# A change to a kernel

A Trainium2 kernel in raw Bass. Each change is traced through the code before it is run; then its result is given, and at the end why.

## The inputs

From the reference program:

~~~python
kernel_name = 'mk_seq_preln_d4_jaxref_r8_9cc96e'
~~~

The reference program's inputs, by name, type and shape:

~~~text
L0_attn_x: float32 [1, 1024, 256]
L0_attn_qn_g: float32 [256]
L0_attn_qn_b: float32 [256]
L0_attn_kvn_g: float32 [256]
L0_attn_kvn_b: float32 [256]
L0_attn_Wq: float32 [256, 256]
L0_attn_bq: float32 [256]
L0_attn_Wkv: float32 [256, 512]
L0_attn_bkv: float32 [512]
L0_attn_Wo: float32 [256, 256]
L0_attn_bo: float32 [256]
L0_attn_ln_g: float32 [16]
L0_attn_ln_b: float32 [16]
L0_ffn_W1: float32 [1024, 256]
L0_ffn_W2: float32 [256, 1024]
L0_ffn_W3: float32 [1024, 256]
L1_attn_WQ_w: float32 [256, 256]
L1_attn_WQ_b: float32 [256]
L1_attn_WK_w: float32 [256, 256]
L1_attn_WK_b: float32 [256]
L1_attn_WV_w: float32 [256, 256]
L1_attn_WV_b: float32 [256]
L1_attn_WO_w: float32 [256, 256]
L1_attn_WO_b: float32 [256]
L1_ffn_w_gate: float32 [256, 1024]
L1_ffn_w_up: float32 [256, 1024]
L1_ffn_w_down: float32 [1024, 256]
L2_attn_W: float32 [512, 256]
L2_attn_b: float32 [512]
L2_ffn_gate_w: float32 [256, 8]
L2_ffn_w_gate_up: float32 [8, 256, 1024]
L2_ffn_w_down: float32 [8, 512, 256]
L2_ffn_shared_gate_up: float32 [256, 1024]
L2_ffn_shared_down: float32 [512, 256]
L3_attn_wq: float32 [256, 256]
L3_attn_wk: float32 [256, 256]
L3_attn_wv: float32 [256, 256]
L3_attn_wo: float32 [256, 256]
L3_ffn_w_gate_up: float32 [2048, 256]
L3_ffn_w_proj: float32 [256, 1024]
~~~

## The kernel

This version passes the check below. Parts that the changes do not touch are left out, as marked.

~~~python
from contextlib import ExitStack
import numpy as np
import concourse.bass as bass
from concourse import mybir
P = 128
N = 1024
D = 256
T = N // P
KD = D // P
H = 1024
HEADS = 16
HD = D // HEADS
GROUPS = 4
GH = HEADS // GROUPS
# ... lines 15 to 17 left out
CH = 512
NC = N // CH
E = 8
# ... lines 21 to 26 left out
AX = mybir.AxisListType
class Chain:
    def __init__(self, eng, sem):
        self.eng, self.sem, self.n, self.base = eng, sem, 0, 0
# ... lines 31 to 36 left out
SPLIT = ((0, 0), (0, 1), (1, 0))
# ... lines 38 to 46 left out
def sem(nc, own, name):
    own.append(nc.alloc_semaphore(name=name))
    return own[-1]
waiting_to_be_freed = []
def stage(work):
    def run(nc, ctx, *args, **kw):
        own = []
# ... lines 54 to 61 left out
def norm_stage(nc, ctx, m, tag, rotary_norm=None, parts=False, side_work=None, loads=(), ident_ready=None,
               scales_ready=None, second_half=None, keep=None):
    done, stats, std_ready = (sem(nc, ctx, tag + x) for x in ("_done", "_stats", "_std"))
# ... lines 65 to 69 left out
    with ExitStack() as tmp:
        def sb(name, shape, dt=F32):
            return tmp.enter_context(nc.sbuf_tensor(tag + name, shape, dt))
# ... lines 73 to 80 left out
        ps = tmp.enter_context(nc.psum_tensor(tag + "ps", [P, 8, CH], F32))
        block = tmp.enter_context(nc.Block())
# ... lines 83 to 145 left out
        def _(act):
            act.activation(warm[:], m.eps5[:], ACT.Sqrt, bias=m.eps5[:])
            for r in range(rounds):
                a = m.x if r == 0 else xn
                for i in range(PAIRS + 1):
# ... lines 151 to 154 left out
                    if i > 0:
                        t = 2 * i - 1
                        act.wait_ge(shift_ready, r * PAIRS + i)
                        act.activation(xn[:, t, :], a[:, t, :], ACT.Identity, bias=shift[:, i - 1:i],
                                       scale=rstd[:, t:t + 1]).then_inc(xn_a, 1)
# ... lines 160 to 202 left out
def rotary_stage(nc, own, m, w, w_ready, xq, xk, bias, z):
# ... lines 204 to 208 left out
    with ExitStack() as tmp:
        def sb(name, shape, dt=F32):
            return tmp.enter_context(nc.sbuf_tensor("rot" + name, shape, dt))
        raw = sb("raw", [P, T, NH2, HD])
# ... lines 213 to 217 left out
        ps = tmp.enter_context(nc.psum_tensor("rotps", [P, T, CH], F32))
        block = tmp.enter_context(nc.Block())
# ... lines 220 to 225 left out
        def wide(a, c):
            return stat(a, c).unsqueeze(2).to_broadcast([P, CT * NH2, HD])
# ... lines 228 to 311 left out
def read_stack(sp, m, g, w):
    for slot, part in enumerate(PARTS_OF[w]):
        src = m.scratch[w, part, g * GH * HD:(g + 1) * GH * HD, :].rearrange("(h d) n -> d h n", d=HD)
# ... lines 315 to 317 left out
def split_stage(nc, own, m, tag, v_all, xs, ws, v_bias, w_ready, bias, scale=None, z=None):
# ... lines 319 to 321 left out
    with ExitStack() as tmp:
        parts = m.parts.rearrange("p (w f i n) -> p w f i n", w=2, f=KD, i=3)
        whole, rest = (tmp.enter_context(nc.sbuf_tensor(tag + n, [P, 2, CH], F32)) for n in ("whole", "rest"))
        ps = tmp.enter_context(nc.psum_tensor(tag + "ps", [P, len(UNITS), CH], F32))
        block = tmp.enter_context(nc.Block())
# ... lines 327 to 349 left out
        def _(act):
# ... lines 351 to 353 left out
            for u, (f, w, c) in enumerate(UNITS):
# ... lines 355 to 357 left out
                act.activation(whole[:, u % 2, :], ps[:, u, :], ACT.Identity, bias=bias[:, w, f:f + 1],
                               scale=1.0 if scale is None else scale[:, w, f:f + 1]).then_inc(whole_s, 1)
# ... lines 360 to 381 left out
        def _(sp):
            def write(n):
                f, w = n // 2, n % 2
                sp.wait_ge(low, (n + 1) * NC)
                dst = m.scratch[w, :, f * P:f * P + P, :].rearrange("i p n -> p i n")
# ... lines 387 to 416 left out
def attention_stage(nc, ctx, m, tag, v_all, oT):
# ... lines 418 to 428 left out
    with ExitStack() as tmp:
        def sb(name, shape, dt=F32):
            return tmp.enter_context(nc.sbuf_tensor(tag + name, shape, dt))
        def pb(name, shape, dt=F32):
            return tmp.enter_context(nc.psum_tensor(tag + name, shape, dt))
# ... lines 434 to 443 left out
        block = tmp.enter_context(nc.Block())
# ... lines 445 to 448 left out
        def _(pe):
# ... lines 450 to 463 left out
            def scores(g, u, first, last):
# ... lines 465 to 473 left out
                lo = max(qc * CH, kt * P)
# ... lines 475 to 477 left out
            def values(g, s, first):
                qc, kt = STEPS[s]
                lo = max(qc * CH, kt * P)
# ... lines 481 to 599 left out
def out_stage(nc, ctx, m, tag, w, w_ready, bias, oT=None, att=None, turned=None):
    names = ("_tr1", "_norm", "_tr2", "_aT", "_mm", "_res", "_rz", "_had_mm", "_had_b", "_had_v", "_biased")
    tr1, norm, tr2, aT_s, mm, res, rzs, had_mm, had_b, had_v, biased = (sem(nc, ctx, tag + x) for x in names)
    with ExitStack() as tmp:
        def sb(name, shape, dt=F32):
            return tmp.enter_context(nc.sbuf_tensor(tag + name, shape, dt))
# ... lines 606 to 614 left out
        block = tmp.enter_context(nc.Block())
# ... lines 616 to 656 left out
        def _(act):
            if turned is not None:
                for i in range(4):
                    act.wait_ge(had_mm, i + 1)
                    act.activation(b1[:, 2 * i:2 * i + 2, :], ps_h[:, i % 2], ACT.Copy, scale=1.0 / 32).then_inc(had_b, 1)
            for t in range(T):
# ... lines 663 to 665 left out
                act.activation(aT[:, t % 2, :], ps2[:, t % 2, 0:D], ACT.Copy).then_inc(aT_s, 1)
        @block.vector
        def _(dve):
            def normalise(t):
# ... lines 670 to 675 left out
                dve.tensor_tensor(a_tm[:, t % 2, :].rearrange("p (h d) -> p h d", d=HD), heads[:, :, 0:HD],
                                  rz[:, t % 2, :, :].to_broadcast([P, HEADS, HD]), ALU.mult).then_inc(norm, 1)
# ... lines 678 to 684 left out
            def butterflies(level):
# ... lines 686 to 693 left out
                dve.tensor_tensor(bv[:, :, 1, :], av[:, :, 0, :], av[:, :, 1, :], ALU.subtract).then_inc(had_v, 1)
# ... lines 695 to 697 left out
                if turned is not None and i in (2, 4, 6):
                    butterflies(i // 2 - 1)
                if i >= 2:
                    add(i - 2)
BS = 128
NB = 23
# ... lines 704 to 721 stand in the diff
    back = [sem(nc, own, tag + "_back%d" % i) for i in range(PAIRS)]
    gu_raw, dn_raw = raws
    xn = m.xn
    with ExitStack() as tmp:
# ... lines 726 to 735 stand in the diff
        one = sb("one", [P, 2, T, E])
        where = sb("where", [P, 2, T, E])
        sel = sb("sel", [P, T, E], BF16)
        top = sb("top", [P, 2, T, 1])
        ix, lead, odds, total = (sb(n, [P, T, 1]) for n in ("ix", "lead", "odds", "total"))
        over = sb("over", [P, E, T])
        blocks_of, ends, starts = (sb(n, [P, E]) for n in ("blocks_of", "ends", "starts"))
        past = sb("past", [P, NB, E])
        ids_f = sb("ids_f", [P, NB])
        ids_i = sb("ids_i", [P, NB], mybir.dt.int32)
        slot_f = sb("slot_f", [P, 2, T])
        slot_i = sb("slot_i", [P, 2, T], mybir.dt.int32)
        ps = tmp.enter_context(nc.psum_tensor(tag + "ps", [P, 8, CH], F32))
        ps_o = ps[:, 4:6, :].rearrange("p b (t d) -> p (b t) d", d=D)
# ... lines 750 to 752 left out
        block = tmp.enter_context(nc.Block())
        index = m.index.unsqueeze(1).to_broadcast([P, T, E])
        @block.tensor
        def _(pe):
# ... lines 757 to 763 left out
            def count():
# ... lines 765 to 767 left out
                pe.matmul(ps_rank, m.before[:], sel[:], start=True, stop=False, skip_group_check=True)
                for t in range(T - 1):
                    later = sel[:, t, :].unsqueeze(1).to_broadcast([P, T - 1 - t, E])
                    ins = pe.matmul(ps_rank[:, t + 1:T, :], m.all_ones[:], later, start=False, stop=(t == T - 2),
                                    skip_group_check=True)
                ins.then_inc(ranks, 1)
# ... lines 774 to 798 stand in the diff
            def turn_h(u):
                b = UNITS[u][1]
                pe.wait_ge(hs, u + 1)
                if b < 2:
                    pe.wait_ge(added, NC)
# ... lines 804 to 815 stand in the diff
                ins.then_inc(yd, 1)
            def shared_down(u):
                _, c, f = UNITS[u]
                pe.wait_ge(hs, u + 1)
# ... lines 820 to 826 stand in the diff
            def find_expert(b):
                if b == 0:
                    pe.wait_ge(ids, 1)
                expert[b] = pe.value_load(ids_i[0:1, b:b + 1], min_val=0, max_val=E - 1)
            expert = {}
            router_products()
            pe.wait_ge(*sh_ready)
            for u, (kind, a, f) in enumerate(UNITS):
                if u == B0:
# ... lines 836 to 843 left out
                if u > 0:
                    if UNITS[u - 1][0] == "shared":
                        shared_down(u - 1)
                    else:
                        turn_h(u - 1)
                if u >= B0 + 2:
                    down(u - 2 - B0)
            turn_h(LAST - 1)
            down(NB - 2)
# ... lines 853 to 862 stand in the diff
                    act.wait_ge(yd, b - 1)
                act.activation(hT[:, b % 2].rearrange("p f n -> p (f n)"), ps[:, 4 + b % 2, :], ACT.Copy).then_inc(he, 1)
# ... lines 865 to 882 stand in the diff
            def wide(a):
                return a[:].to_broadcast([P, T, E])
            def choose(i, rows):
                peak, mask = top[:, i], one[:, i]
                c.step(dve.tensor_reduce(peak[:, :, 0], rows, AX.X, ALU.max))
                if i == 1:
                    dve.tensor_tensor(lead[:], top[:, 1], top[:, 0], ALU.subtract).then_inc(ex, 1)
                c.step(dve.tensor_tensor(eq[:], rows, peak.to_broadcast([P, T, E]), ALU.is_ge))
                c.step(dve.tensor_tensor(eq[:], eq[:], index, ALU.mult))
                c.step(dve.tensor_reduce(ix[:, :, 0], eq[:], AX.X, ALU.min))
                c.step(dve.tensor_tensor(mask, index, wide(ix), ALU.is_equal))
            def choices():
# ... lines 895 to 902 left out
                dve.tensor_copy(xn[:, 0, :, WEIGHT:WEIGHT + 1], top[:, 0]).then_inc(slots, 1)
                dve.tensor_tensor(xn[:, 1, :, WEIGHT:WEIGHT + 1], odds[:], top[:, 0], ALU.mult).then_inc(slots, 1)
            def places():
# ... lines 906 to 916 left out
                c.step(dve.tensor_tensor(past[:], m.steps[:, T + E:T + E + NB].unsqueeze(2).to_broadcast([P, NB, E]),
                                         ends[:].unsqueeze(1).to_broadcast([P, NB, E]), ALU.is_ge))
                c.step(dve.tensor_reduce(ids_f[:], past[:], AX.X, ALU.add))
                dve.tensor_scalar(ids_i[:], ids_f[:], float(E - 1), None, ALU.min).then_inc(ids, 1)
            def add_shared(half):
                dve.wait_ge(used, FT * (half + 1))
                for t in range(TC):
# ... lines 924 to 955 stand in the diff
                for i in range(2):
                    if i == 1:
                        dve.wait_ge(sums, q + 1)
                    tiles = slice(2 * q, 2 * q + 2)
                    ins = dve.tensor_tensor(m.x[:, tiles, :], y_back[:, i, tiles, :], m.x[:, tiles, :], ALU.add)
                    if i == 0:
# ... lines 962 to 974 stand in the diff
            for q in range(PAIRS):
                tiles = slice(2 * q, 2 * q + 2)
                for i in range(2):
                    sp.dma_start(y_back[:, i, tiles, :], by_tile[:, i, tiles, :]).then_inc(back[q], 16)
        @block.gpsimd
        def _(pool):
            pool.wait_ge(*zeroed)
            pool.wait_ge(copied, 1)
            pool.wait_ge(slots, 4)
            for t in range(T):
                for i in range(2):
                    pool.indirect_dma_start(xs[:, :], bass.IndirectOffsetOnAxis(ap=slot_i[:, i, t:t + 1], axis=0),
                                            xn[:, i, t, :], None).then_inc(placed, 16)
            for b in range(NB):
                pool.wait_ge(ye, b + 1)
                dest = x_in[:, b % XS, DEST:DEST + 1].bitcast(mybir.dt.int32)
                pool.indirect_dma_start(ys[:, :], bass.IndirectOffsetOnAxis(ap=dest, axis=0), y[:, b % YS, :], None)\
                    .then_inc(sent[b % YS], 16)
@stage
def ffn_stage(nc, ctx, m, tag, ft, raw, parts, ready, sets=1, scale=None, sums=False, loads=None, side_work=None, routed=False,
              out=None, ternary=None):
    names = ("_gu", "_sg", "_h", "_hp", "_down", "_added", "_sq", "_acc", "_sum", "_rms", "_inv", "_hi", "_whi", "_wlo")
    gu, sgs, hs, hp, down, added, sqs, acc_s, sum_s, rms, inv, hi, whi, wlo = (sem(nc, ctx, tag + x) for x in names)
    U = NC * ft
    W = ft * P
    TC = CH // P
    OB = 1 if sums else 2
    combos = SPLIT if raw else EXACT
    LAG = 2
    HS = 2
    with ExitStack() as tmp:
        def sb(name, shape, dt=F32):
            return tmp.enter_context(nc.sbuf_tensor(tag + name, shape, dt))
        router = Router(nc, ctx, tmp, m, scale, tag + "router") if routed else None
        sg = sb("sg", [P, 2, CH])
# ... lines 1010 to 1016 left out
        ps_o = tmp.enter_context(nc.psum_tensor(tag + "ps_o", [P, OB, TC, D], F32))
        ps_q = tmp.enter_context(nc.psum_tensor(tag + "ps_q", [P, CH], F32)) if sums else None
        block = tmp.enter_context(nc.Block())
        def piece(a, f):
# ... lines 1021 to 1087 left out
        def _(act):
# ... lines 1089 to 1121 left out
            def root(c):
                act.wait_ge(sum_s, c + 1)
                act.activation(rt[:, c, :], ps_q[:, c * TC:(c + 1) * TC], ACT.Sqrt, bias=m.epsf[:],
                               scale=1.0 / H).then_inc(rms, 1)
# ... lines 1126 to 1130 left out
        def _(dve):
# ... lines 1132 to 1139 left out
            def add(base, p, c):
# ... lines 1141 to 1145 left out
                for t in range(TC):
                    xt = m.x[:, c * TC + t, :]
# ... lines 1148 to 1209 left out
        if out is not None:
            @block.sync
            def _(sp):
                for c in range(NC):
                    sp.wait_ge(added, c + 1)
                    dst = out[0][c * CH:c * CH + CH, :].rearrange("(t p) d -> p t d", p=P)
# ... lines 1216 to 1222 left out
def sparse_ffn_stage(nc, ctx, m, tag, raw, parts, ready):
    names = ("_gu", "_sg", "_h", "_cast", "_keep", "_down", "_added", "_abs", "_cmp", "_cnt", "_whi", "_wlo", "_sel")
    gu, sgs, hs, cast, keep, down, added, abss, cmps, cnt_s, whi, wlo, sel = (sem(nc, ctx, tag + x) for x in names)
    TC = CH // P
    NB = H // P // 4
    NU = NC * NB
    with ExitStack() as tmp:
        def sb(name, shape, dt=F32):
            return tmp.enter_context(nc.sbuf_tensor(tag + name, shape, dt))
        sg = sb("sg", [P, 2, CH])
# ... lines 1233 to 1239 left out
        ps_o = tmp.enter_context(nc.psum_tensor(tag + "ps_o", [P, 2, TC, D], F32))
        block = tmp.enter_context(nc.Block())
        PAIRS = {(0, 1): 0, (0, 2): 1, (1, 2): 3, (0, 3): 2, (1, 3): 4, (2, 3): 5}
        def piece(a, f):
# ... lines 1244 to 1281 left out
        def _(act):
# ... lines 1283 to 1288 left out
            def magnitude(n):
                act.wait_ge(hs, n + 1)
                if n >= 4:
                    act.wait_ge(cmps, n // 4)
                act.activation(ab[:, n % 4, :], h[:, n // 4 % 2, n % 4, :], ACT.Abs).then_inc(abss, 1)
# ... lines 1294 to 1313 left out
        def _(dve):
# ... lines 1315 to 1321 left out
            def add(c):
                dve.wait_ge(down, (c + 1) * NB)
                for t in range(TC):
                    xt = m.x[:, c * TC + t, :]
# ... lines 1326 to 1361 left out
            for b in range(NU):
                for j, work in enumerate((compare, count, select, low_part)):
                    n = b * 4 + j
                    dve.wait_ge(sgs, n + 1)
                    if j == 0 and b >= 2:
                        dve.wait_ge(keep, 4 * b - 4)
                    dve.tensor_tensor(h[:, b % 2, j, :], sg[:, n % 2, :], ps_u[:, n % 2, :], ALU.mult).then_inc(hs, 1)
# ... lines 1369 to 1383 left out
def recurrence_stage(nc, ctx, m, w, loads):
    mm, ga, sc, tr = (sem(nc, ctx, "rec_" + n) for n in ("mm", "ga", "sc", "tr"))
    with ExitStack() as tmp:
        gv = tmp.enter_context(nc.sbuf_tensor("rec_gv", [P, 4, N], F32))
        hid = tmp.enter_context(nc.sbuf_tensor("rec_hid", [P, KD, N], F32))
        ps = tmp.enter_context(nc.psum_tensor("rec_ps", [P, 8, CH], F32))
        block = tmp.enter_context(nc.Block())
# ... lines 1391 to 1414 left out
        def _(sp):
            for dst, src, s in loads:
                sp.dma_start(dst, src).then_inc(s, 16)
        @block.vector
        def _(dve):
            for k in range(KD):
                dve.wait_ge(ga, 4 * k + 4)
                dve.tensor_tensor_scan(hid[:, k, :], gv[:, k, :], gv[:, 2 + k, :], 0.0, ALU.mult, ALU.add)\
                   .then_inc(sc, 1)
            for k in range(KD):
                for half in range(2):
                    dve.wait_ge(tr, 2 * k + half + 1)
                    xt = m.x[:, 4 * half:4 * half + 4, k * P:k * P + P]
                    dve.tensor_tensor(xt, ps[:, 2 * k + half, :].rearrange("p (t d) -> p t d", t=4), xt, ALU.add)
@stage
# ... lines 1430 to 1436 stand in the diff
        s, mx, pr = (sb(n, [P, T, HEADS]) for n in ("s", "mx", "pr"))
        ps = tmp.enter_context(nc.psum_tensor("one_qkv", [P, RING, 2, CH], F32))
        ps_b = tmp.enter_context(nc.psum_tensor("one_blocks", [P, 2, N], BF16))
        block = tmp.enter_context(nc.Block())
        def bank(n):
            dst = blocks[n][1]
            i = ps_b[:, n % 2, :]
            if len(dst.shape) == 4:
# ... lines 1445 to 1449 left out
        def _(pe):
            pe.wait_ge(*w_ready)
            for t in range(T):
                if t >= RING:
                    pe.wait_ge(used, t - RING + 1)
# ... lines 1455 to 1467 left out
        def _(act):
            for i in range(T + 1):
                if i < T:
                    act.wait_ge(mm, i + 1)
                    act.activation(att[:, i, :], ps[:, i % RING, 0, D:2 * D], ACT.Copy).then_inc(k_copied, 1)
                if i > 0:
                    t = i - 1
                    act.wait_ge(ready, t + 1)
                    act.activation(pr[:, t, :], s[:, t, :], ACT.Exp, scale=HD ** -0.5).then_inc(ex, 1)
                    if t < len(blocks):
                        act.wait_ge(turned, t + 1)
                        act.activation(blocks[t][1], bank(t), ACT.Copy).then_inc(copied, 1)
        @block.vector
        def _(dve):
            c = Chain(dve, chain)
            def scores(t):
# ... lines 1484 to 1487 left out
                dve.tensor_tensor(s[:, t, :], s[:, t, :], mx[:, t, :], ALU.subtract).then_inc(ready, 1)
            def weigh(t):
                dve.wait_ge(ex, t + 1)
                c.step(dve.tensor_reduce(s[:, t, :], pr[:, t, :].unsqueeze(2), AX.X, ALU.add))
                c.step(dve.reciprocal(s[:, t, :], s[:, t, :]))
                c.step(dve.tensor_tensor(pr[:, t, :], pr[:, t, :], s[:, t, :], ALU.mult))
                dve.tensor_tensor(heads(att[:, t, :]), heads(ps[:, t % RING, 1, 0:D]),
                                  pr[:, t, :].unsqueeze(2).to_broadcast([P, HEADS, HD]), ALU.mult).then_inc(used, 1)
            for t in range(T + 1):
                if t < T:
                    scores(t)
# ... lines 1499 to 1554 stand in the diff
        m = Mem()
        def sb(name, shape, dt=F32, stack=ctx):
            return stack.enter_context(nc.sbuf_tensor(name, shape, dt))
        m.x = sb("x", [P, T, D])
        m.ident = sb("ident", [P, P])
        m.identb = sb("identb", [P, P], BF16)
        m.above = sb("above", [P, P], BF16)
# ... lines 1562 to 1566 left out
        index = sb("index", [P, E])
        xs = nc.dram_tensor("slots_in", [NB * BS, ROW], F32, kind="Internal").ap()
        ys = nc.dram_tensor("rows_out", [2 * N + NB * BS, D], F32, kind="Internal").ap()
        m.index = index[:]
        m.gate_w = sb("gate_w", [P, KD, E])
        m.l2b = sb("l2b", [P, 4])
        s = {n: ctx.enter_context(nc.semaphore("load_" + n)) for n in
             ("x", "x_rest", "consts", "l0", "wa0", "a", "l1", "wa1", "a1", "wa2", "b", "zeroed", "experts", "wa3", "raw", "out")}
        made = {n: ctx.enter_context(nc.semaphore("made_" + n)) for n in ("wp1", "wp2")}
        m.consts_ready = (s["consts"], 16 * 5)
        rows = lambda a: a.rearrange("(k p) n -> p k n", p=P)
        wide = lambda a: a.partition_broadcast(P)
        column = lambda a: a.rearrange("(k p) -> p k", p=P)
        I = H // 2
        def on(name, loads):
            return [(dst, src, s[name]) for dst, src in loads]
        def attn_weights(dst, ws):
            return [(dst[:, :, i * D:i * D + D], rows(ap[w])) for i, w in enumerate(ws)]
        def ffn_buffers(stack, tag, width, raw=True, parts=2):
            def pair(name, dt):
                return (sb(tag + name + "_gu", [P, KD, 2 * width], dt, stack), sb(tag + name + "_dn", [P, width // P, D], dt, stack))
# ... lines 1588 to 1593 left out
            return [sb(tag + n, [P, KD, width], F32R, stack) for n in ("hi", "lo")]
# ... lines 1595 to 1598 left out
            return [sb(tag + n, [P, KD, N], F32R, stack) for n in ("hi", "lo")]
        def stack_buffers(stack, layer):
            m.stacks = [sb(n + layer, [P, GROUPS, GH, N], BF16, stack=stack) for n in ("qs", "ks")]
            m.parts = sb("parts" + layer, [P, 2 * KD * 3 * N], BF16, stack=stack)[:]
            m.scratch = nc.dram_tensor("scratch" + layer, [2, 3, D, N], BF16, kind="Internal").ap()
            m.stacked = ctx.enter_context(nc.semaphore("stacked" + layer))
            m.stacked_ones = ctx.enter_context(nc.semaphore("stacked_ones" + layer))
            m.written = [ctx.enter_context(nc.semaphore("written%s_%d" % (layer, n))) for n in range(2 * KD)]
        def attention(stack, layer, v_all, wa, ready, bias, turned=None):
# ... lines 1608 to 1610 left out
        with ExitStack() as ffn0:
            raw0 = tuple(sb(n, sh, stack=ffn0) for n, sh in (("raw0_gu", [P, KD, 2 * H]), ("raw0_dn", [P, H // P, D])))
            with ExitStack() as l1w:
                wa1 = sb("wa1", [P, KD, 4 * D], stack=l1w)
                with ExitStack() as l0:
# ... lines 1616 to 1652 left out
                    def casts(pool):
# ... lines 1654 to 1670 left out
                with ExitStack() as tmp:
                    _, parts = ffn_buffers(tmp, "f0", H, raw=False)
# ... lines 1673 to 1690 left out
            with ExitStack() as tmp:
                _, parts = ffn_buffers(tmp, "f1", H, raw=False)
# ... lines 1693 to 1697 left out
        tern_all = sb("tern", [P, TERN], BF16)
        tern = [tern_all[:, 0:2 * H * KD].rearrange("p (r d) -> p r d", d=D),
                tern_all[:, 2 * H * KD:].rearrange("p (k h) -> p k h", h=H)]
        with ExitStack() as moe:
            gu_raw = sb("gu_raw", [P, E, KD, 2 * I], stack=moe)
            dn_raw = sb("dn_raw", [P, E, I // P, D], stack=moe)
            shared = (sb("shared_gu", [P, KD, 2 * I], stack=moe), sb("shared_dn", [P, I // P, D], stack=moe))
# ... lines 1705 to 1707 left out
            m.before, m.all_ones = (sb(n, [P, P], BF16, moe) for n in ("before", "all_ones"))
# ... lines 1709 to 1714 left out
            with ExitStack() as rec:
# ... lines 1716 to 1722 left out
                m.xp = x_parts(rec, "x4")
                wp2 = weight_buffers(rec, "wp2", 2 * D)
                def prepare(pool):
                    weight_parts(pool, wa2[:], wp2, (s["wa2"], 16 * 6), made["wp2"])
                    pool.tensor_copy(m.before[:], before32[:])
                    pool.memset(m.all_ones[:], 1.0)
                norm_stage(nc, ctx, m, "n4", parts=True, loads=loads, side_work=prepare)
# ... lines 1730 to 1743 stand in the diff
            for k in range(KD):
                for r in range(0, 2 * H // P, 8):
                    blocks.append(([tern[0][:, r + i, k * P:k * P + P] for i in range(8)],
                                   parts[0][0][:, k, r * P:(r + 8) * P].rearrange("p (r c) -> p r c", c=P)))
            for r in range(KD):
                blocks.append(([tern[1][:, r, i * P:i * P + P] for i in range(8)], parts[1][0][:, :, r * P:r * P + P]))
            with ExitStack() as tmp:
                wa3 = sb("wa3", [P, KD, 4 * D], stack=tmp)
                m.xT = sb("xT6", [P, KD, N], stack=tmp)
                norm_stage(nc, ctx, m, "n6", loads=on("wa3", attn_weights(wa3, ("L3QT", "L3KT", "L3VT", "L3OT"))))
                att = sb("att", [P, T, D], stack=tmp)
                single_key_stage(nc, ctx, m, wa3, (s["wa3"], 64), att, blocks)
# ... lines 1756 to 1762 stand in the diff
    a = {"x": i["L0_attn_x"][0]}
    for n in ("L0_attn_qn_g", "L0_attn_qn_b", "L0_attn_kvn_g", "L0_attn_kvn_b", "L0_attn_bq", "L0_attn_bkv",
              "L0_attn_bo", "L0_attn_Wq", "L0_attn_Wkv", "L0_attn_Wo",
              "L1_attn_WQ_b", "L1_attn_WK_b", "L1_attn_WV_b", "L1_attn_WO_b", "L2_attn_b", "L2_ffn_gate_w",
              "L2_ffn_w_gate_up", "L2_ffn_w_down", "L2_ffn_shared_gate_up", "L2_ffn_shared_down",
              "L3_ffn_w_gate_up", "L3_ffn_w_proj"):
# ... lines 1769 to 1808 left out
~~~

## The check

Each version is built for the chip and then run in the instruction-level simulator with its race detector on. The run must end, and the outputs must be finite and agree with the reference within bounds. A version can fail by a data race, a semaphore race, a deadlock, NaN or inf, wrong values, a read of memory that it has not written, or a refusal by the build. The simulator fills memory that was never written with NaN and refuses most reads of bytes that still belong to an earlier tile. The race detector takes semaphore waits and drains, with what follows from them, as order. Queue order serves between TensorE's matmuls and transposes, except in the row-tile case below; on another engine it does not order a compute instruction's write after an earlier compute instruction's read, whatever the distance. It also counts as data races, when nothing orders them, two engines on one PSUM bank and 32-partition quadrant, reads included; two matmuls from different row tiles of one tiling mode into one bank and quadrant; and two Pool instructions in which different Q7 cores both read or both write the same 16 partitions, the cores being counted from each operand's start partition. A wait on an engine's compute instruction covers its earlier compute instructions. Most reads of SBUF or PSUM bytes last written under another tensor's name are refused, padding included.

## Change 1, to the kernel above

~~~diff
--- before.py
+++ after.py
@@ -704,18 +704,19 @@
 ROW = D + 2
 DEST, WEIGHT = D, D + 1
 @stage
-def moe_stage(nc, own, m, tag, sh, raws, tern, sh_ready, raws_ready, xs, ys, zeroed, tern_loads):
+def moe_stage(nc, own, m, tag, sh, raws, tern, sh_ready, raws_ready, xs, ys, zeroed):
     names = ("_logits", "_ex", "_route", "_picked", "_ranks", "_slots", "_copied", "_placed", "_ids",
-             "_gu", "_sg", "_h", "_used", "_added", "_xt", "_xe", "_ht", "_he", "_y", "_ye", "_sums")
+             "_gu", "_sg", "_h", "_used", "_added", "_xt", "_xhi", "_xlo", "_whi", "_wlo", "_wend", "_he", "_y", "_ye", "_sums")
     (logits, ex, route, picked, ranks, slots, copied, placed, ids,
-     gu, sgs, hs, used, added, xt, xe, ht, he, yd, ye, sums) = (sem(nc, own, tag + x) for x in names)
+     gu, sgs, hs, used, added, xt, xhi, xlo, whi, wlo, wend, he, yd, ye, sums) = (sem(nc, own, tag + x) for x in names)
     I = H // 2
     FT = I // P
     TC = CH // P
     UNITS = [("shared", c, f) for c in range(NC) for f in range(FT)] + [("block", b, 0) for b in range(NB)]
     B0 = NC * FT
+    TERN_LATE = [B0 + 1, B0 + 4, B0 + 7]
     LAST = len(UNITS)
-    XS, YS = 8, 4
+    XS, YS, HS, LS = 6, 4, 3, 2
     PAIRS = T // 2
     got = [sem(nc, own, tag + "_got%d" % i) for i in range(XS)]
     sent = [sem(nc, own, tag + "_sent%d" % i) for i in range(YS)]
@@ -726,10 +727,11 @@
         def sb(name, shape, dt=F32):
             return tmp.enter_context(nc.sbuf_tensor(tag + name, shape, dt))
         sg = sb("sg", [P, 2, CH])
-        h = sb("h", [P, 2, CH])
         hT = m.xT[:, 0, :].rearrange("p (i f n) -> p i f n", i=2, f=FT)
         x_in = sb("x_in", [P, XS, ROW])
-        xT_b = sb("xT_b", [P, 2, KD, BS])
+        xT_b = [sb("xT_" + n, [P, 2, KD, BS], F32R) for n in ("hi", "lo")]
+        w_hi = sb("w_hi", [P, HS, 2 * I], F32R)
+        w_lo = sb("w_lo", [P, LS, 2 * I], F32R)
         y = m.xT[:, 1, :].rearrange("p (i d) -> p i d", i=YS)
         y_back = gu_raw[:, 0:2].rearrange("p e k n -> p (e k n)").rearrange("p (i t d) -> p i t d", i=2, t=T)
         lg, eq, at = (sb(n, [P, T, E]) for n in ("lg", "eq", "at"))
@@ -774,25 +776,29 @@
             def gate_up(u):
                 kind, a, f = UNITS[u]
                 if kind == "block":
-                    pe.wait_ge(xe, a + 1)
-                    if a == 0:
-                        pe.wait_ge(*raws_ready)
+                    pe.wait_ge(xlo, a + 1)
                 if u >= 2:
                     pe.wait_ge(hs, u - 1)
-                for s in range(2):
+                if kind == "block":
                     for k in range(KD):
-                        o = ps[:, 2 * s + u % 2, :]
-                        if kind == "shared":
-                            ins = pe.matmul(o, sh[0][:, k, s * I + f * P:s * I + f * P + P], m.xT[:, k, a * CH:a * CH + CH],
-                                            start=(k == 0), stop=(k == KD - 1))
-                        else:
-                            w = gu_raw[:, bass.ds(expert[a], 1), k, s * I:s * I + I].rearrange("p a n -> p (a n)")
-                            ins = pe.matmul(o, xT_b[:, a % 2, k, :], w, start=(k == 0), stop=(k == KD - 1))
+                        pe.wait_ge(wlo, KD * a + k + 1)
+                        for s in range(2):
+                            for q, (wp, xp) in enumerate(SPLIT):
+                                ins = pe.matmul(ps[:, 2 * s + u % 2, :], xT_b[xp][:, a % 2, k, :],
+                                                (w_hi[:, (KD * a + k) % HS], w_lo[:, (KD * a + k) % LS])[wp][:, s * I:s * I + I],
+                                                start=(k == 0 and q == 0), stop=(k == KD - 1 and q == 2))
+                        if k == 0:
+                            ins.then_inc(wend, 1)
+                else:
+                    for s in range(2):
+                        for k in range(KD):
+                            ins = pe.matmul(ps[:, 2 * s + u % 2, :], sh[0][:, k, s * I + f * P:s * I + f * P + P],
+                                            m.xT[:, k, a * CH:a * CH + CH], start=(k == 0), stop=(k == KD - 1))
                 ins.then_inc(gu, 1)
             def turn_x(b):
                 pe.wait_ge(got[b % XS], 16 * (b // XS + 1))
                 if b >= 1:
-                    pe.wait_ge(xe, b)
+                    pe.wait_ge(xlo, b)
                 for k in range(KD):
                     ins = pe.transpose(ps[:, 7, k * BS:k * BS + BS], x_in[:, b % XS, k * P:k * P + P], m.ident[:])
                 ins.then_inc(xt, 1)
@@ -804,12 +810,14 @@
                 else:
                     pe.wait_ge(he, b - 1)
                 for f in range(FT):
-                    ins = pe.transpose(ps[:, 4 + b % 2, f * BS:f * BS + BS], h[:, u % 2, f * P:f * P + P], m.ident[:])
+                    ins = pe.transpose(ps[:, 4 + b % 2, f * BS:f * BS + BS], sg[:, u % 2, f * P:f * P + P], m.ident[:])
                 ins.then_inc(used, 1)
             def down(b):
                 pe.wait_ge(he, b + 1)
                 if b >= 1:
                     pe.wait_ge(ye, b)
+                if b == 0:
+                    pe.wait_ge(*raws_ready)
                 for f in range(FT):
                     w = dn_raw[:, bass.ds(expert[b], 1), f, :].rearrange("p a n -> p (a n)")
                     ins = pe.matmul(ps[:, 6, 0:D], hT[:, b % 2, f, :], w, start=(f == 0), stop=(f == FT - 1))
@@ -820,7 +828,7 @@
                 if c > 0 and f == 0:
                     pe.wait_ge(added, c)
                 for t in range(TC):
-                    ins = pe.matmul(ps_o[:, t, :], h[:, u % 2, t * P:t * P + P], sh[1][:, f, :],
+                    ins = pe.matmul(ps_o[:, t, :], sg[:, u % 2, t * P:t * P + P], sh[1][:, f, :],
                                     start=(f == 0 and t % 2 == 0), stop=(f == FT - 1 and t % 2 == 1),
                                     skip_group_check=True)
                 ins.then_inc(used, 1)
@@ -853,10 +861,34 @@
             down(NB - 1)
         @block.scalar
         def _(act):
-            def x_part(b):
+            def find_expert(b):
+                if b == 0:
+                    act.wait_ge(ids, 1)
+                expert[b] = act.value_load(ids_i[0:1, b:b + 1], min_val=0, max_val=E - 1)
+            def x_high(b):
                 act.wait_ge(xt, b + 1)
-                act.activation(xT_b[:, b % 2], ps[:, 7, 0:KD * BS].rearrange("p (k n) -> p k n", k=KD), ACT.Copy)\
-                   .then_inc(xe, 1)
+                if b >= 2:
+                    act.wait_ge(gu, B0 + b - 1)
+                act.activation(xT_b[0][:, b % 2], ps[:, 7, 0:KD * BS].rearrange("p (k n) -> p k n", k=KD), ACT.Copy)\
+                   .then_inc(xhi, 1)
+            def w_high(b):
+                if b == 0:
+                    act.wait_ge(*raws_ready)
+                    act.wait_ge(placed, 16 * 2 * T)
+                for k in range(KD):
+                    free = KD * b + k - HS
+                    if free >= 0 and free % KD == 0:
+                        act.wait_ge(wend, free // KD + 1)
+                    elif free >= 0:
+                        act.wait_ge(gu, B0 + free // KD + 1)
+                    raw = gu_raw[:, bass.ds(expert[b], 1), k, :].rearrange("p a n -> p (a n)")
+                    act.activation(w_hi[:, (KD * b + k) % HS, :], raw, ACT.Copy).then_inc(whi, 1)
+            def y_out(b):
+                act.wait_ge(yd, b + 1)
+                if b >= YS:
+                    act.wait_ge(sent[b % YS], 16 * (b // YS))
+                act.activation(y[:, b % YS, :], ps[:, 6, 0:D], ACT.Copy, scale=x_in[:, b % XS, WEIGHT:WEIGHT + 1])\
+                   .then_inc(ye, 1)
             def h_part(b):
                 act.wait_ge(used, B0 + b + 1)
                 if b >= 2:
@@ -865,18 +897,37 @@
             act.activation(xn[:, 1, :, 0:D], xn[:, 0, :, 0:D], ACT.Copy).then_inc(copied, 1)
             act.wait_ge(ex, 1)
             act.activation(odds[:], lead[:], ACT.Exp).then_inc(ex, 1)
+            expert = {}
             for u, (kind, a, f) in enumerate(UNITS):
-                if u == B0:
-                    x_part(0)
                 act.wait_ge(gu, u + 1)
-                if u >= 2:
-                    act.wait_ge(hs, u - 1)
                 act.activation(sg[:, u % 2, :], ps[:, u % 2, :], ACT.Silu).then_inc(sgs, 1)
+                if u in (1, 2, 3):
+                    tern.cast(act, u - 1)
+                if u in (3, 4, 5):
+                    tern.magnitude(act, u - 3)
+                if u == B0 - 2:
+                    find_expert(0)
+                    find_expert(1)
+                if u == B0 - 1:
+                    w_high(0)
+                    x_high(0)
+                    w_high(1)
                 if B0 <= u < LAST - 1:
-                    x_part(a + 1)
+                    x_high(a + 1)
                 if u > B0:
                     h_part(a - 1)
+                if u >= B0 + 2:
+                    y_out(a - 2)
+                if B0 <= u < LAST - 2:
+                    find_expert(a + 2)
+                    w_high(a + 2)
+                if u in TERN_LATE:
+                    tern.cast(act, 3 + TERN_LATE.index(u))
+                if u - 1 in TERN_LATE:
+                    tern.magnitude(act, 3 + TERN_LATE.index(u - 1))
             h_part(NB - 1)
+            y_out(NB - 2)
+            y_out(NB - 1)
         @block.vector
         def _(dve):
             c = Chain(dve, route)
@@ -924,32 +975,51 @@
                     i = half * TC + t
                     ins = dve.tensor_tensor(m.x[:, i, :], ps_o[:, t, :], m.x[:, i, :], ALU.add)
                 ins.then_inc(added, 1)
-            def y_out(b):
-                dve.wait_ge(yd, b + 1)
-                if b >= YS:
-                    dve.wait_ge(sent[b % YS], 16 * (b // YS))
-                dve.tensor_scalar(y[:, b % YS, :], ps[:, 6, 0:D], x_in[:, b % XS, WEIGHT:WEIGHT + 1], None, ALU.mult)\
-                   .then_inc(ye, 1)
+            def find_expert(b):
+                expert[b] = dve.value_load(ids_i[0:1, b:b + 1], min_val=0, max_val=E - 1)
+            def x_low(b):
+                dve.wait_ge(xhi, b + 1)
+                dve.tensor_tensor(xT_b[1][:, b % 2], ps[:, 7, 0:KD * BS].rearrange("p (k n) -> p k n", k=KD),
+                                  xT_b[0][:, b % 2].bitcast(F32), ALU.subtract).then_inc(xlo, 1)
+            def w_low_part(b):
+                for k in range(KD):
+                    raw = gu_raw[:, bass.ds(expert[b], 1), k, :].rearrange("p a n -> p (a n)")
+                    dve.wait_ge(whi, KD * b + k + 1)
+                    free = KD * b + k - LS
+                    if free >= 0 and free % KD == 0:
+                        dve.wait_ge(wend, free // KD + 1)
+                    elif free >= 0:
+                        dve.wait_ge(gu, B0 + free // KD + 1)
+                    dve.tensor_tensor(w_lo[:, (KD * b + k) % LS, :], raw, w_hi[:, (KD * b + k) % HS, :].bitcast(F32), ALU.subtract)\
+                       .then_inc(wlo, 1)
             steps = 0
             dve.wait_ge(*m.gate_ready)
             dve.tensor_copy(xn[:, :, :, DEST].bitcast(mybir.dt.int32), m.dest[:]).then_inc(slots, 1)
             choices()
             places()
+            expert = {}
             for u, (kind, a, f) in enumerate(UNITS):
                 dve.wait_ge(sgs, u + 1)
-                if u >= 2:
-                    dve.wait_ge(used, u - 1)
-                dve.tensor_tensor(h[:, u % 2, :], sg[:, u % 2, :], ps[:, 2 + u % 2, :], ALU.mult).then_inc(hs, 1)
+                dve.tensor_tensor(sg[:, u % 2, :], sg[:, u % 2, :], ps[:, 2 + u % 2, :], ALU.mult).then_inc(hs, 1)
                 if u in (FT, 2 * FT):
                     add_shared(u // FT - 1)
-                if u >= B0 + 2:
-                    y_out(u - 2 - B0)
-                for _ in range(3 if B0 < u else 0):
+                if u == B0 - 2:
+                    dve.wait_ge(ids, 1)
+                    find_expert(0)
+                    find_expert(1)
+                if u == B0 - 1:
+                    w_low_part(0)
+                    x_low(0)
+                    w_low_part(1)
+                if B0 <= u < LAST - 1:
+                    x_low(a + 1)
+                if B0 <= u < LAST - 2:
+                    find_expert(a + 2)
+                    w_low_part(a + 2)
+                for _ in range(4 if 3 <= u < B0 - 1 else 2 if B0 + 2 <= u else 0):
                     if steps < PIECES * TERN_STEPS:
                         tern.step(dve, steps // TERN_STEPS, steps % TERN_STEPS)
                         steps += 1
-            y_out(NB - 2)
-            y_out(NB - 1)
             dve.wait_ge(added, NC)
             for q in range(PAIRS):
                 dve.wait_ge(back[q], 32)
@@ -962,13 +1032,19 @@
                         ins.then_inc(sums, 1)
         @block.sync
         def _(sp):
-            for dst, src, s in tern_loads:
-                sp.dma_start(dst, src).then_inc(s, 16)
+            for piece in range(Ternary.RING):
+                tern.load(sp, piece)
+            for piece in range(Ternary.RING, PIECES - 1):
+                sp.wait_ge(tern.casts, piece - Ternary.RING + 1)
+                tern.load(sp, piece)
             sp.wait_ge(placed, 16 * 2 * T)
             for b in range(NB):
                 if b >= XS:
-                    sp.wait_ge(sent[b % YS], 16 * ((b - XS) // YS + 1))
+                    sp.wait_ge(sent[(b - XS) % YS], 16 * ((b - XS) // YS + 1))
                 sp.dma_start(x_in[:, b % XS, :], xs[b * BS:b * BS + BS, :]).then_inc(got[b % XS], 16)
+                if b == XS + 2:
+                    sp.wait_ge(tern.casts, PIECES - Ternary.RING)
+                    tern.load(sp, PIECES - 1)
             for i in range(YS):
                 sp.wait_ge(sent[i], 16 * ((NB - i + YS - 1) // YS))
             by_tile = ys[0:2 * N, :].rearrange("(i t p) d -> p i t d", i=2, p=P)
@@ -1430,7 +1506,7 @@
 def single_key_stage(nc, own, m, w, w_ready, att, blocks):
     names = ("mm", "ready", "chain", "ex", "used", "turned", "copied", "k_copied")
     mm, ready, chain, ex, used, turned, copied, k_copied = (sem(nc, own, "one_" + x) for x in names)
-    RING = 3
+    RING = 2
     with ExitStack() as tmp:
         def sb(name, shape):
             return tmp.enter_context(nc.sbuf_tensor("one_" + name, shape, F32))
@@ -1499,56 +1575,71 @@
                 if t > 0:
                     weigh(t - 1)
 TERN = 2 * H * KD + D * H // P
-TERN_STEPS = 8
+TERN_STEPS = 6
 PIECES = 6
 class Ternary:
     G = 64
-    def __init__(self, nc, stack, ctx, raw, w, ready):
-        self.raw, self.w, self.ready = raw, w, ready
+    RING = 2
+    def __init__(self, nc, stack, ctx, w, pieces):
+        self.w, self.pieces = w, pieces
         self.size = TERN // PIECES
-        self.done = ctx.enter_context(nc.semaphore("tern_done"))
+        self.casts, self.sizes, self.done = (ctx.enter_context(nc.semaphore("tern_" + n)) for n in ("casts", "sizes", "done"))
+        self.loaded = [ctx.enter_context(nc.semaphore("tern_loaded%d" % i)) for i in range(self.RING)]
         NG = self.size // self.G
         def sb(name, shape, dt):
             return stack.enter_context(nc.sbuf_tensor(name, shape, dt))
-        self.a, self.b = (sb(n, [P, NG, self.G], BF16) for n in ("tern_a", "tern_b"))
+        self.raw = sb("tern_raw", [P, self.RING, self.size], F32)
+        self.mag, self.a, self.b = (sb(n, [P, NG, self.G], BF16) for n in ("tern_mag", "tern_a", "tern_b"))
         self.total, self.limit = (sb(n, [P, NG, 1], F32) for n in ("tern_total", "tern_limit"))
         self.scale = sb("tern_scale", [P, NG, 1], BF16)
+    def groups(self, piece):
+        return self.w[:, piece * self.size:(piece + 1) * self.size].rearrange("p (g e) -> p g e", e=self.G)
+    def load(self, sp, piece):
+        src = self.pieces[piece]
+        dst = self.raw[:, piece % self.RING, :]
+        if len(src.shape) == 3:
+            dst = dst.rearrange("p (r d) -> p r d", d=src.shape[2])
+        sp.dma_start(dst, src).then_inc(self.loaded[piece % self.RING], 16)
+    def cast(self, act, piece):
+        act.wait_ge(self.loaded[piece % self.RING], 16 * (piece // self.RING + 1))
+        act.activation(self.w[:, piece * self.size:(piece + 1) * self.size], self.raw[:, piece % self.RING, :], ACT.Copy)\
+           .then_inc(self.casts, 1)
+    def magnitude(self, act, piece):
+        act.wait_ge(self.casts, piece + 1)
+        if piece > 0:
+            act.wait_ge(self.done, (piece - 1) * (TERN_STEPS + 2) + 4)
+        act.activation(self.mag[:], self.groups(piece), ACT.Abs).then_inc(self.sizes, 1)
     def step(self, dve, piece, n):
-        NG, G = self.size // self.G, self.G
-        groups = lambda t: t[:, piece * self.size:(piece + 1) * self.size].rearrange("p (g e) -> p g e", e=G)
-        wide = lambda v: v[:].to_broadcast([P, NG, G])
+        NG = self.size // self.G
+        wide = lambda v: v[:].to_broadcast([P, NG, self.G])
         bits = lambda t: t.bitcast(mybir.dt.uint16)
-        w = groups(self.w)
-        before = piece * (TERN_STEPS + 1) + n
+        w = self.groups(piece)
+        before = piece * (TERN_STEPS + 2) + n
         def after(count):
             dve.wait_ge(self.done, before + count)
         if n == 0:
-            dve.wait_ge(*self.ready)
-            dve.tensor_copy(w, groups(self.raw)).then_inc(self.done, 1)
+            dve.wait_ge(self.sizes, piece + 1)
+            dve.tensor_reduce(self.total[:, :, 0], self.mag[:], AX.X, ALU.add).then_inc(self.done, 1)
+            after(1)
+            dve.tensor_scalar(self.scale[:], self.total[:], 1.0 / self.G, 1e-8, ALU.mult, ALU.max).then_inc(self.done, 1)
+            after(2)
+            dve.tensor_scalar(self.limit[:], self.scale[:], 257.0 / 512.0, None, ALU.mult)\
+               .then_inc(self.done, 1)
         elif n == 1:
-            after(0)
-            dve.tensor_reduce(self.total[:, :, 0], w, AX.X, ALU.add, apply_absolute_value=True).then_inc(self.done, 1)
+            after(2)
+            dve.tensor_tensor(self.b[:], self.mag[:], wide(self.limit), ALU.is_gt).then_inc(self.done, 1)
         elif n == 2:
-            after(0)
-            dve.tensor_scalar(self.scale[:], self.total[:], 1.0 / G, 1e-8, ALU.mult, ALU.max).then_inc(self.done, 1)
-            dve.scalar_tensor_tensor(out=self.a[:], in0=w, scalar=-1.0, in1=w, op0=ALU.mult, op1=ALU.max)
-            after(1)
-            dve.tensor_scalar(self.limit[:], self.scale[:], 257.0 / 512.0, None, ALU.mult).then_inc(self.done, 1)
+            after(2)
+            dve.tensor_tensor(self.a[:], self.b[:], wide(self.scale), ALU.mult).then_inc(self.done, 1)
         elif n == 3:
-            after(1)
-            dve.tensor_tensor(self.b[:], self.a[:], wide(self.limit), ALU.is_gt).then_inc(self.done, 1)
-        elif n == 4:
-            after(1)
-            dve.tensor_tensor(self.a[:], self.b[:], wide(self.scale), ALU.mult).then_inc(self.done, 1)
-        elif n == 5:
-            after(1)
+            after(2)
             dve.scalar_tensor_tensor(out=bits(self.b[:]), in0=bits(w), scalar=0x8000, in1=bits(self.a[:]),
                                      op0=ALU.bitwise_and, op1=ALU.bitwise_or).then_inc(self.done, 1)
-        elif n == 6:
-            after(1)
+        elif n == 4:
+            after(2)
             dve.tensor_tensor(self.a[:], self.b[:], w, ALU.subtract).then_inc(self.done, 1)
-        elif n == 7:
-            after(1)
+        elif n == 5:
+            after(2)
             dve.tensor_tensor(w, w, self.a[:], ALU.add).then_inc(self.done, 1)
 def build(nc, ap, out):
     with ExitStack() as ctx:
@@ -1730,14 +1821,13 @@
                 recurrence_stage(nc, ctx, m, wp2, loads=expert_loads(3, 6))
             m.xT = sb("xT5", [P, KD, N], stack=moe)
             m.xn = sb("xn5", [P, 2, T, ROW], stack=moe)
-            t_raw = sb("traw", [P, TERN], stack=moe)
             norm_stage(nc, ctx, m, "n5", keep=m.xn[:, 0, :, 0:D], loads=expert_loads(6, 8))
-            ternary = Ternary(nc, moe, ctx, t_raw, tern_all, (s["raw"], 32))
-            tern_loads = on("raw", [
-                (t_raw[:, 0:2 * H * KD].rearrange("p (r d) -> p r d", d=D), rows(ap["L3_ffn_w_gate_up"])),
-                (t_raw[:, 2 * H * KD:].rearrange("p (k h) -> p k h", h=H), rows(ap["L3_ffn_w_proj"]))])
+            R = 2 * H // P // 4
+            gu_rows, dn_rows = rows(ap["L3_ffn_w_gate_up"]), rows(ap["L3_ffn_w_proj"])
+            ternary = Ternary(nc, moe, ctx, tern_all, [gu_rows[:, i * R:i * R + R, :] for i in range(4)] +
+                              [dn_rows[:, k, :] for k in range(KD)])
             moe_stage(nc, ctx, m, "f2", shared, (gu_raw, dn_raw), ternary, (s["b"], 32), (s["experts"], 16 * 2 * E),
-                      xs, ys, (s["zeroed"], 32), tern_loads)
+                      xs, ys, (s["zeroed"], 32))
         with ExitStack() as last:
             _, parts = ffn_buffers(last, "f3", H, raw=False, parts=1)
             blocks = []
@@ -1756,7 +1846,7 @@
                 out_stage(nc, ctx, m, "o3", wa3[:, :, 3 * D:4 * D], (s["wa3"], 64), None, att=att)
             m.xp = x_parts(last, "x7")
             norm_stage(nc, ctx, m, "n7", parts=True)
-            ffn_stage(nc, ctx, m, "f3", H // P, None, (parts,), lambda *_: (s["raw"], 32), sums=True,
+            ffn_stage(nc, ctx, m, "f3", H // P, None, (parts,), lambda *_: (ternary.done, PIECES * (TERN_STEPS + 2)), sums=True,
                       out=(out, s["out"]))
 def host_arrays(inputs):
     i = {k: np.asarray(v) for k, v in inputs.items()}
~~~

### Trace

1. Hunks in order.
 - `moe_stage`: `tern_loads` goes. Semaphores `xe`, `ht` go and `xhi, xlo, whi, wlo, wend` come. `XS` 8 to 6, `HS=3`, `LS=2`.
 - Buffers: `h` goes, `xT_b` becomes an F32R hi/lo pair, and rings `w_hi` and `w_lo` are new.
 - PE: block `gate_up` does three F32R products per (k, s); `turn_h` and `shared_down` read `sg`; `raws_ready` moves to `down`.
 - ACT: `x_high`, `w_high`, `y_out` and the ternary cast and magnitude work.
 - DVE: in-place multiply in `sg`, `x_low`, `w_low_part`, new ternary pacing.
 - SP: ternary pieces loaded through a ring of 2; the `sent` wait index changes.
 - `single_key_stage`: `RING` 3 to 2.
 - `Ternary`: new buffers and counts; the final `ready` is `ternary.done` at 48.

2. Constants: KD=2, FT=4, B0=8, NB=23, LAST=31. Is `sg[:, u % 2]` overwritten too early, now that ACT's wait on `hs` is gone? ACT at u waits `gu >= u+1`. PE issues `shared_down(u-2)` or `turn_h(u-2)` in trip u-1, before `gate_up(u)`. The Trainium skill's TensorE page says matmuls complete in program order, so `gu` covers that read. That read in turn waited `hs >= u-1`, which covers the DVE multiply. PSUM banks 0 to 3 are guarded by `pe.wait_ge(hs, u - 1)`. Closed.

3. The `w_hi` ring, j = 2b+k, slot j%3. j=0,1,2 need no wait. For j=3, `free=0`, so `wend >= 1`, which fires after k=0 of block 0. For j=4, `free=1`, so `gu >= 9`, block 0 finished. At b=10, j=20 has free=17 and waits `gu >= 17`, block 8; j=21 has free=18 and waits `wend >= 10`, block 9's k=0. DVE's reads of these slots are covered because PE waited `wlo`. Last, b=22: j=44 has free=41 and `gu >= 29`, j=45 has free=42 and `wend >= 22`. Correct.

4. The `w_lo` ring, slot j%2. j=2 has free=0 and waits `wend >= 1`; j=3 has free=1 and waits `gu >= 9`. Generally block b waits `wend >= b` and `gu >= 8+b`, the last uses by block b-1. Correct.

5. Can these waits form a cycle at u=7? ACT issues `w_high(0)`, `x_high(0)`, then `w_high(1)`, which stops for `wend >= 1`. DVE issues multiply(7), `w_low_part(0)`, `x_low(0)`, then waits `wend >= 1` and `gu >= 9`. `gate_up(8)` needs `xlo >= 1`, `wlo` 1 and 2, and `hs >= 7`; all precede those stops. `placed >= 512` comes from Pool after `slots` and `copied`, both issued before the unit loops. The position of `turn_x` is in left-out PE lines; its printed waits are `got` and `xlo >= b`, and ACT formerly met its result at u=8 before waiting `gu >= 9`. No cycle.

6. Middle trip u=16, a=8. `x_high(9)` waits `gu >= 16`, unit 15, the last reader of that xT slot. `h_part(7)` waits for `turn_h(15)`. `y_out(6)` waits `yd >= 7`: `down(6)` needs `he >= 7` from ACT at u=15 and `ye >= 6` likewise. `w_high(10)` waits `gu >= 17`, then `wend >= 10`, which is `gate_up(17)` at k=0: `hs >= 16`, `xlo >= 10` from DVE at u=16, and `wlo >= 19` from DVE at u=15. None depends on what ACT does after its stop. At the end, `h_part(22)`, `y_out(21)`, `y_out(22)` match `down(21)`, which needs `ye >= 21`, and `down(22)`. Closed.

7. PSUM. Bank 7: `x_low` waits `xhi`, and `turn_x(b)` waits `xlo >= b`, so PE, ACT and DVE take turns. Bank 6: `down(b)` waits `ye >= b`, and ACT waits `yd`. Banks 4 and 5 keep `added` and `he`. The two groups open in `gate_up` lie in different banks (0/2 or 1/3), and each has one start and one stop, so `first_mm` of one leaves the other's bits alone.

8. x_in with XS=6: before loading b, SP waits for block b-6: b=6 waits `sent[0] >= 16`, b=10 waits `sent[0] >= 32`, b=22 waits block 16 with `sent[0] >= 80`. That covers Pool's DEST read, ACT's WEIGHT read and PE's transposes through `ye`. `y` is in `m.xT[:, 1]`; its shared reads end with `gate_up(7)`, and `y_out(0)` is at u=10. Slot reuse waits `sent`.

9. SP and the ternary ring: pieces 0 and 1 at once, then 2, 3, 4 after `casts` 1, 2, 3, which ACT gives at u=1, 2, 3. `cast(2)` needs `loaded[0] >= 32`, given after cast 0. Piece 5 comes at b=8 after `casts >= 4` from u=9; b=8 needs block 2 sent, whose `y_out` is at u=12. `cast(5)` waits at u=15, so no cycle. Each `loaded` semaphore has one DMA in flight. Its count of 16 is full completion, per the Trainium skill's DMA page.

10. Ternary counts: n=0 adds 3, n=1 to 5 add 1 each: 8 = TERN_STEPS+2. n=1 waits base+3, n=5 waits base+7; both exact. `magnitude(piece)` waits (piece-1)*8+4, after the last reader of `mag`. The next piece's write of `total` is ordered through `sizes`, whose producer waited `done`; `scale` and `limit` by `after(1)` and `after(2)`.

11. Pacing: DVE at u=3..6 runs 4 steps each, 16 in all. `magnitude(1)` at ACT u=4 needs `done >= 4` from u=3; `magnitude(2)` needs 12 from DVE u=4. From u=10 it runs 2 each: piece 3 starts at u=11, with its magnitude issued at u=10 needing 20 (22 is already reached). Piece 4 starts at u=14, magnitude at u=13; piece 5 at u=17, magnitude at u=16. The 36th step is at u=19. `done` reaches 48, as `ffn_stage` asks.

12. Values and operands. Pieces are 4×[P,4,256] and 2×[P,1024], each 1024 wide, matching TERN=6144 and the order of `tern`. Absolute value before the reduction is the same sum. SPLIT gives hi·hi, w_hi·x_lo, w_lo·x_hi; both matmul operands are F32R. `x_low` has one PSUM input only. `wait_ge(ids, 1)` precedes the new `value_load`s. `gu_raw` is read by ACT after `raws_ready`, by DVE after `whi`; `dn_raw` by PE after `raws_ready`. `y_back` is written after all `sent`, hence after these reads.

13. `RING=2` in the single-key stage: PE trip t waits `used >= t-1`, given by `weigh(t-2)` in DVE trip t-1, after `scores(t-1)`. That needs `mm >= t` only, and the exp of t-2 at ACT trip t-1. No cycle. The K half was copied by ACT before that exp, so the reuse is ordered. PSUM falls from 8 to 6 banks.

14. Space. Added: xT 4096, w_hi 12288, w_lo 8192, tern_raw 8192, mag 2048: 34816 B. Removed: traw 24576, h 4096, old xT 2048, x_in 2064: 32784 B. Net +2032 B. The printed buffers at the MoE peak come to about 210300 B of about 212,800, leaving roughly 2.5 KB for left-out constants. The total cannot be closed, so this is a remaining risk.

15. No fault follows from the printed lines. The riskiest new access is ACT's overwrite of `w_hi`, with its stop inside the loop; `wend`/`gu`, reached only after PE's `wait_ge(wlo, ...)`, closes it. Next come the SBUF margin and the unseen PE lines around u=8. The forecast is a pass.

Verdict before the run: it passes the check (chance of passing: 79 in 100).

### Result

The version passed the check. It also gave the right result on a Trainium2 chip.

## Why change 1 passed

A near version deadlocked:

~~~text
DeadlockException: Deadlock detected!
simulate(): machine quiescent with 11 timeline(s) still parked — deadlock:
  Core 0: DVE waits for ACT, ACT waits for PE, PE waits for DVE.
  Core 0: DVE is stuck at I-11864 (TensorReduce, kernel.py:1622): tern_sizes (Sem149) is 3 and must be >= 4. ACT I-10931 (Activation, kernel.py:1611) would add 1, but comes 3 instructions after I-14235, where ACT is stuck; 2 more instructions would add to it.
  Core 0: ACT is stuck at I-14235 (FusedRegOps, just before kernel.py:885): f2_wend (Sem172) is 3 and must be >= 4. PE I-9409 (Matmult, kernel.py:787) would add 1, but comes 6 instructions after I-9403, where PE is stuck; 19 more instructions would add to it.
[cut]
~~~

From that version to this one:

~~~diff
--- before.py
+++ after.py
@@ -715,5 +715,5 @@
     UNITS = [("shared", c, f) for c in range(NC) for f in range(FT)] + [("block", b, 0) for b in range(NB)]
     B0 = NC * FT
-    TERN_LATE = [B0 + 1, B0 + 6, B0 + 11]
+    TERN_LATE = [B0 + 1, B0 + 4, B0 + 7]
     LAST = len(UNITS)
     XS, YS, HS, LS = 6, 4, 3, 2
@@ -1017,5 +1017,5 @@
                     find_expert(a + 2)
                     w_low_part(a + 2)
-                for _ in range(4 if 3 <= u < B0 - 1 else 2 if B0 <= u else 0):
+                for _ in range(4 if 3 <= u < B0 - 1 else 2 if B0 + 2 <= u else 0):
                     if steps < PIECES * TERN_STEPS:
                         tern.step(dve, steps // TERN_STEPS, steps % TERN_STEPS)
@@ -1043,5 +1043,5 @@
                     sp.wait_ge(sent[(b - XS) % YS], 16 * ((b - XS) // YS + 1))
                 sp.dma_start(x_in[:, b % XS, :], xs[b * BS:b * BS + BS, :]).then_inc(got[b % XS], 16)
-                if b == 2 * XS:
+                if b == XS + 2:
                     sp.wait_ge(tern.casts, PIECES - Ternary.RING)
                     tern.load(sp, PIECES - 1)
~~~

The easiest place to break is the ternary work interleaved with the expert blocks. DVE step 18 opens piece 3 and waits `self.sizes, piece + 1`, that is 4. `magnitude(3)` comes at ACT u=10, behind `w_high(4)`, which needs `wend` 4. PE gives that in `gate_up(11)` at k=0, which needs `xlo` 4 from DVE u=10.

Here `2 if B0 + 2 <= u` puts step 18 at u=11, after `x_low(3)`, so the chain completes. In the near version step 18 ran at the end of u=9. DVE stopped on `tern_sizes` 3 of 4 and ACT on `f2_wend` 3 of 4. PE stood six instructions before the increment, which is on the last of the six k=0 products, so it stood just ahead of the first of them, likely on `xlo` 4.

The other two edits belong together. With the old `TERN_LATE`, `magnitude(4)` would come at ACT u=15, though even the later pacing opens piece 4 at DVE u=14. With the new one, `cast(5)` is at u=15. A load after b=12 would need block 6 sent, whose `y_out` is at u=16, so an earlier place, such as `b == XS + 2`, is needed (both mixtures not run). The rule, in-order queues joined by semaphore waits must form no cycle, follows from the code and the message.

The trace in hindsight. The forecast was right. Step 11 decided it: piece openings at DVE u=11, 14 and 17 against magnitudes at ACT u=10, 13 and 16. Step 9 closed the matching load, and step 6 traced ACT's `wend` stop to DVE's work of the same trip. Step 11 did not itself join that stop to the magnitude queued behind `w_high`; the two steps together give the reason. One number is false: step 5 gives `placed >= 512`, but `16 * 2 * T` with T = 8 is 256, which is what Pool's 16 scatters give. The argument there does not depend on it. Step 14 left space open; its 34816, 32784 and 2032 bytes recount, and the pass settles that the build has room. Steps 2 and 5 rested partly on left-out PE lines, for the places of `gate_up` and `turn_x`; the pass settles that doubt for the simulator, and the separate chip result was right.

To carry over. When side work is paced into in-order ACT and DVE queues beside a ring, place each handoff by trip and include the ring waits in front of its producer. Check that the consumer's wait comes after everything those ring waits need from the consumer's own queue, and check the DMA feeding it the same way.
